# A change to a kernel

A Trainium2 kernel in raw Bass. Each change is traced through the code before it is run; then its result is given, and at the end why.

## The inputs

From the reference program:

~~~python
kernel_name = 'mk_lm_tower_d1_tok_ids768_r4_317f6e'
~~~

The reference program's inputs, by name, type and shape:

~~~text
x: int32 [16, 128]
mask_BS_i1_0: int32 [16, 128]
L0_tok_tok_table: float32 [30522, 192]
L0_tok_seg_table: float32 [2, 192]
L0_tok_pos_table: float32 [128, 192]
L0_tok_gamma: float32 [192]
L0_tok_beta: float32 [192]
L0_attn_qA: float32 [192, 48]
L0_attn_qB: float32 [48, 192]
L0_attn_kA: float32 [192, 48]
L0_attn_kB: float32 [48, 192]
L0_attn_vA: float32 [192, 48]
L0_attn_vB: float32 [48, 192]
L0_attn_o_w: float32 [192, 192]
L0_ffn_w_fc: float32 [768, 192]
L0_ffn_b_fc: float32 [768]
L0_ffn_w_proj: float32 [192, 768]
L0_ffn_b_proj: float32 [192]
L0_ffn_alpha_e: float32 [3]
L0_ffn_alpha_r: float32 [3]
~~~

## The kernel

This version passes the check below. Parts that the changes do not touch are left out, as marked.

~~~python
import concourse.bass as bass
from concourse import mybir
from contextlib import ExitStack
B, T, D = 16, 128, 192
HEADS, HD = 6, 32
# ... lines 6 to 11 stand in the diff
GROUP = 4
NG = B // GROUP
GT = GROUP * T
HC = HID // 128
EPS = 1e-5
MASKED = -1e30
SCALE = float(HD) ** -0.5
EMBEDS, RATIOS = (96, 144, 192), (2, 3, 4)
NC9 = len(EMBEDS) * len(RATIOS)
# ... lines 21 to 32 stand in the diff
        def sb(name, shape, dt=fp32):
            return ctx.enter_context(nc.sbuf_tensor(name, shape, dt))
        def sem(name):
            return ctx.enter_context(nc.semaphore(name))
        ids_sb = sb("ids_sb", [T, B], mybir.dt.int32)
        seg_i = sb("seg_i", [T, B], mybir.dt.int32)
        seg_f = sb("seg_f", [T, B])
        seg_rows = sb("seg_rows", [T, 2 * D])
        seg_diff = sb("seg_diff", [T, D])
# ... lines 42 to 63 stand in the diff
        ident = sb("ident", [128, 128])
        ident_b = sb("ident_b", [128, 128], bf16)
        causal = sb("causal", [128, T], bf16)
        half_neg = sb("half_neg", [T, 1])
        eps_sb = sb("eps_sb", [T, 1])
        H = sb("H", [T, B * D])
        seg_add = sb("seg_add", [T, D])
        emb_sum = sb("emb_sum", [T, D])
        bn = [sb(f"bn{k}", [T, 6]) for k in range(3)]
        mv = [sb(f"mv{k}", [T, 2]) for k in range(3)]
# ... lines 74 to 80 stand in the diff
        qkT = sb("qkT", [KH, 4 * T])
        vaug = sb("vaug", [T, B * HEADS * VW])
        smax = sb("smax", [T, HEADS])
        nmax = sb("nmax", [T, HEADS])
        p = sb("p", [T, HEADS * T])
        pT = sb("pT", [T, HEADS * T])
        rsum = sb("rsum", [T, HEADS])
# ... lines 88 to 95 stand in the diff
        ps_s = pb("ps_s", HPB)
        s_bank = [ps_s[:, j * PB:(j + 1) * PB] for j in range(HPB)]
        s_all = ps_s[:, :].rearrange("p (j n) -> p j n", j=HPB)[:, :, 0:2 * T]
        ps_w = [ps_qk, ps_v, *s_bank, ps_pv]
        ps_c = [ps_ow, ps_x]
        ps_h = [ps_x, *s_bank[:2]]
        ps_y = [ps_qk, ps_v, ps_pv, ps_ow]
        ids_in = sem("ids_in")
        emb_in = sem("emb_in")
        attn_in = sem("attn_in")
        rope_in = sem("rope_in")
        ffn_in = sem("ffn_in")
        tok_in = [sem(f"tok_in{b}") for b in range(B)]
        tok_rows = sem("tok_rows")
        pool_c = sem("pool_c")
# ... lines 111 to 117 stand in the diff
        emb_done = sem("emb_done")
        stats = [sem(f"stats{k}") for k in range(3)]
        rstd_done = [sem(f"rstd_done{k}") for k in range(3)]
        ve_done = [sem(f"ve_done{k}") for k in range(3)]
        bn_done = [sem(f"bn_done{k}") for k in range(3)]
        seg_added = sem("seg_added")
        emb_summed = sem("emb_summed")
        scaled = sem("scaled")
        h1_done = sem("h1_done")
        rope_parts = sem("rope_parts")
        smax_done = sem("smax_done")
# ... lines 129 to 134 stand in the diff
        qk_ps = sem("qk_ps")
        v_ps = sem("v_ps")
        v_done = sem("v_done")
        qk_done = sem("qk_done")
        qkT_ps = sem("qkT_ps")
        qkT_done = sem("qkT_done")
        s_ps = sem("s_ps")
        max_done = sem("max_done")
        p_done = sem("p_done")
        pT_ps = sem("pT_ps")
        pT_done = sem("pT_done")
        pv_ps = sem("pv_ps")
        o_done = sem("o_done")
# ... lines 148 to 160 stand in the diff
        def row(t, b):
            return t[:, bass.ts(b, D)]
        def pipeline(eng, step, after=None):
            for t in range(FIRST, STEADY[0]):
                step(t)
                if after:
                    after(t)
            with eng.Fori(STEADY[0], STEADY[1]) as t:
# ... lines 169 to 174 stand in the diff
            eng.wait_ge(sem, count)
        def is_row(t, d):
# ... lines 177 to 182 stand in the diff
            sp.dma_start(seg_i[:, :], seg).then_inc(emb_in, 16)
            sp.dma_start(seg_rows[:, :], seg_table.partition_broadcast(T)).then_inc(emb_in, 16)
            sp.dma_start(pos_sb[:, :], pos_table).then_inc(emb_in, 16)
            sp.dma_start(gamma_sb[:, :], gamma.partition_broadcast(T)).then_inc(emb_in, 16)
# ... lines 187 to 201 stand in the diff
            def gather(b):
                pool.indirect_dma_start(out=row(H, b), out_offset=None, in_=tok_table,
                                        in_offset=bass.IndirectOffsetOnAxis(ap=ids_sb[:, b:b + 1], axis=0))\
                    .then_inc(tok_in[b], 16)
            for b in range(AHEAD):
                gather(b)
# ... lines 208 to 214 stand in the diff
            pool.wait_ge(pool_c, 7)
            for m in (ident, ident_b):
                pool.affine_select(out=m[:, :], in_=m[:, :], compare_op=ALU.not_equal, fill=1.0, base=0,
# ... lines 218 to 224 stand in the diff
                pool.wait_ge(ve_done[k], b + 1)
# ... lines 226 to 258 stand in the diff
                pool.tensor_tensor(rows, rows, b1[:, :].unsqueeze(1).to_broadcast([T, GROUP, D]), ALU.add)\
                    .then_inc(res_done, 1)
        @block.scalar
        def _(act):
            act.dma_start(projA[:, :], qkvA).then_inc(attn_in, 16)
# ... lines 264 to 285 stand in the diff
                    act.copy(vaug[:, bass.ts(b, HEADS * VW)].rearrange("p (h e) -> p h e", e=VW)[:, :, 0:HD],
                             ps_v[:, 0:D].rearrange("p (h e) -> p h e", e=HD)).then_inc(v_done, 1)
                if is_row(t, LAG_S):
                    b = t - LAG_S
                    act.wait_ge(max_done, b + 1)
                    if later(t, LAG_S):
                        act.wait_ge(pT_ps, b)
                    for h in range(HEADS):
                        e = act.activation(p[:, h * T:(h + 1) * T],
                                           s_bank[h // 2][:, (h % 2) * T:(h % 2 + 1) * T],
                                           ACT.Exp, bias=nmax[:, h:h + 1], scale=SCALE)
                    e.then_inc(p_done, 1)
                if is_row(t, -LEAD_LN1):
                    b = t + LEAD_LN1
# ... lines 300 to 306 stand in the diff
                    if later(t):
                        act.wait_ge(s_ps, b)
                    act.copy(qkT[:, :], ps_qk[0:KH, 0:4 * T]).then_inc(qkT_done, 1)
                if is_row(t, LAG_S):
                    b = t - LAG_S
                    act.wait_ge(pT_ps, b + 1)
                    if later(t, LAG_S):
                        act.wait_ge(pv_ps, b)
                    act.copy(pT[:, :].rearrange("p (j n) -> p j n", j=HPB), s_all).then_inc(pT_done, 1)
                if is_row(t, LAG_PV):
                    b = t - LAG_PV
                    act.wait_ge(oT_ps, b + 1)
                    if later(t, LAG_PV):
                        act.wait_ge(ow_ps, b)
                    act.copy(oT[:, :], ps_pv[0:KH, 0:2 * T]).then_inc(oT_done, 1)
# ... lines 322 to 338 stand in the diff
        @block.vector
        def _(dve):
            dve.wait_ge(emb_in, 5 * 16)
            dve.tensor_copy(seg_f[:, :], seg_i[:, :]).then_inc(seg_done, 1)
# ... lines 343 to 348 stand in the diff
                wait_apart(dve, bn_done[k], b + 1)
                dve.bn_aggr(mv[k][:, :], bn[k][:, :]).then_inc(stats[k], 1)
            def normalize(k, b, dst, x, done):
# ... lines 352 to 377 stand in the diff
                    sp3 = sin_part[:, :].rearrange("p (h e) -> p h e", e=HD)
                    half = HD // 2
                    dve.wait_ge(qk_ps, b + 1)
                    if later(t, 0):
                        dve.wait_ge(qk_done, b)
                    dve.tensor_tensor(cos_part[:, :].rearrange("p (h e) -> p h e", e=HD), q3,
                                      cos_sb[:, :].unsqueeze(1).to_broadcast([T, 2 * HEADS, HD]), ALU.mult)\
                       .then_inc(rope_parts, 1)
                    dve.tensor_tensor(sp3[:, :, 0:half], q3[:, :, half:HD],
                                      sin_sb[:, 0:half].unsqueeze(1).to_broadcast([T, 2 * HEADS, half]),
                                      ALU.mult).then_inc(rope_parts, 1)
                    dve.tensor_tensor(sp3[:, :, half:HD], q3[:, :, 0:half],
                                      sin_sb[:, half:HD].unsqueeze(1).to_broadcast([T, 2 * HEADS, half]),
                                      ALU.mult).then_inc(rope_parts, 1)
                    dve.wait_ge(rope_parts, 3 * b + 3)
                    if later(t, 0):
                        dve.wait_ge(qkT_ps, b)
                    dve.tensor_tensor(qk[:, :], cos_part[:, :], sin_part[:, :], ALU.add).then_inc(qk_done, 1)
                if is_row(t, LAG_S):
                    b = t - LAG_S
# ... lines 398 to 402 left out
                    if later(t, LAG_S):
                        dve.wait_ge(p_done, b)
                    dve.tensor_scalar(nmax[:, :], smax[:, :], -SCALE, None, ALU.mult).then_inc(max_done, 1)
                if is_row(t, LAG_PV):
                    b = t - LAG_PV
                    pv3 = ps_pv[:, 0:HEADS * VW].rearrange("p (h e) -> p h e", e=VW)
                    dve.wait_ge(pv_ps, b + 1)
                    dve.reciprocal(rsum[:, :].unsqueeze(2), pv3[:, :, HD:VW]).then_inc(rsum_done, 1)
                    dve.wait_ge(rsum_done, b + 1)
                    if later(t, LAG_PV):
                        dve.wait_ge(oT_ps, b)
                    dve.tensor_tensor(o[:, :].rearrange("p (h e) -> p h e", e=HD), pv3[:, :, 0:HD],
                                      rsum[:, :].unsqueeze(2).to_broadcast([T, HEADS, HD]), ALU.mult)\
                       .then_inc(o_done, 1)
                if is_row(t, LAG_OW):
                    b = t - LAG_OW
                    dve.wait_ge(ow_ps, b + 1)
# ... lines 420 to 486 stand in the diff
                    if later(t, LAG_S):
                        pe.wait_ge(pT_done, b)
                    for c in range(2):
                        for j in range(HPB):
                            pe.matmul(s_bank[j][:, c * T:(c + 1) * T], ident_b[:, :], causal[:, :],
                                      start=True, stop=False)
                        for j in range(HPB):
                            part = slice(j * HD, (j + 1) * HD)
                            mm = pe.matmul(s_bank[j][:, c * T:(c + 1) * T], qkT[part, c * T:(c + 1) * T],
                                           qkT[part, (2 + c) * T:(3 + c) * T], start=False,
                                           stop=True)
                    mm.then_inc(s_ps, 1)
                if is_row(t, LAG_OW):
                    b = t - LAG_OW
                    pe.wait_ge(oT_done, b + 1)
                    if later(t, LAG_X2):
                        pe.wait_ge(x2T_done, b - 1)
                    elif later(t, LAG_OW):
                        pe.wait_ge(h1_done, b)
                    for c in range(2):
                        mm = pe.matmul(ps_ow[:, 0:D], oT[:, c * T:(c + 1) * T], wo_sb[:, c * D:(c + 1) * D],
                                       start=(c == 0), stop=(c == 1))
                    mm.then_inc(ow_ps, 1)
                if is_row(t, LAG_PV):
# ... lines 511 to 513 left out
                    if later(t, LAG_PV):
                        pe.wait_ge(oT_done, b)
                    for h in range(HEADS):
                        s = 2 * (h % HPB) + h // HPB
                        mm = pe.matmul(ps_pv[:, h * VW:(h + 1) * VW], pT[:, s * T:(s + 1) * T],
                                       vaug[:, bass.ds(b * (HEADS * VW) + h * VW, VW)], start=True, stop=True,
                                       skip_group_check=True)
                    mm.then_inc(pv_ps, 1)
                if is_row(t, 0):
                    b = t
                    pe.wait_ge(qk_done, b + 1)
                    for c in range(4):
                        mm = pe.transpose(ps_qk[0:KH, c * T:(c + 1) * T], qk[:, c * KH:(c + 1) * KH], ident[:, :])
                    mm.then_inc(qkT_ps, 1)
                if is_row(t, -LEAD_LN1):
                    b = t + LEAD_LN1
# ... lines 530 to 537 stand in the diff
                    pe.wait_ge(o_done, b + 1)
                    for c in range(2):
                        mm = pe.transpose(ps_pv[0:KH, c * T:(c + 1) * T], o[:, c * KH:(c + 1) * KH], ident[:, :])
                    mm.then_inc(oT_ps, 1)
                if is_row(t, LAG_X2):
                    b = t - LAG_X2
                    pe.wait_ge(x2_done, b + 1)
                    if not isinstance(b, int) or b + 1 < B:
# ... lines 546 to 553 stand in the diff
                    pe.wait_ge(p_done, b + 1)
                    for h in range(HEADS):
                        mm = pe.transpose(s_bank[h // 2][:, (h % 2) * T:(h % 2 + 1) * T],
                                          p[:, h * T:(h + 1) * T], ident[:, :])
                    mm.then_inc(pT_ps, 1)
            def coefficients(t):
                for n in COEF_STEPS.get(t, ()):
                    pe.wait_ge(mix_done, 2)
# ... lines 562 to 608 stand in the diff
    from concourse.bass_utils import run_bass_kernel_spmd
    a = {k: np.asarray(v) for k, v in inputs.items()}
    t = lambda k: a[k].T
    f = np.float32
    inv = f(1.0) / np.power(f(10000.0), np.arange(0, HD, 2, dtype=f) / f(HD))
    angle = np.outer(np.arange(T, dtype=f), inv).astype(f)
    cos, sin = np.cos(angle).astype(f), np.sin(angle).astype(f)
    arrays = {
        "ids": t("x"),
        "seg": t("mask_BS_i1_0"),
        "tok_table": a["L0_tok_tok_table"],
        "seg_table": a["L0_tok_seg_table"].reshape(-1),
# ... lines 621 to 636 stand in the diff
    }
    arrays = {k: np.ascontiguousarray(v) for k, v in arrays.items()}
    nc = bacc.Bacc("TRN2", target_bir_lowering=False, num_devices=1)
    args = [nc.dram_tensor(f"in_{k}", v.shape, mybir.dt.from_np(v.dtype), kind="ExternalInput").ap()
            for k, v in arrays.items()]
    out = nc.dram_tensor("out_0", (B, T, D), mybir.dt.float32, kind="ExternalOutput").ap()
# ... lines 643 to 645 left out
~~~

## The check

Each version is built for the chip and then run in the instruction-level simulator with its race detector on. The run must end, and the outputs must be finite and agree with the reference within bounds. A version can fail by a data race, a semaphore race, a deadlock, NaN or inf, wrong values, a read of memory that it has not written, or a refusal by the build. The simulator fills memory that was never written with NaN and refuses most reads of bytes that still belong to an earlier tile.

## Change 1, to the kernel above

~~~diff
--- before.py
+++ after.py
@@ -6,6 +6,8 @@
 RANK = 48
 HID = 768
 KH = D // 2
+KC = 2 * D // 128
+PARTS = [(k, 128, "hi") for k in range(KC)] + [(0, 128, "lo"), (1, D - 128, "lo")]
 HPB = HEADS // 2
 PB = 512
 VW = HD + 1
@@ -21,12 +23,18 @@
 LAG_S, LAG_PV, LAG_OW, LAG_X2 = 1, 2, 3, 4
 LEAD_EMB, LEAD_ST0, LEAD_LN0, LEAD_LN1 = 4, 3, 2, 1
 FIRST, LAST = -LEAD_EMB, B - 1 + LAG_X2
-COEF_STEPS = {0: range(0, 3), 1: range(3, 7), 2: range(7, 4 + HC + 1)}
-AHEAD = 3
+N0 = 2 * KC
+NCOEF = N0 + HC + 1
+COEF_STEPS = {0: range(0, 4), 1: range(4, 8), 2: range(8, NCOEF)}
+AHEAD = 4
+EARLY = 0
+SPLIT_STEPS = {B - LEAD_EMB: range(0, 4), B - LEAD_EMB + 1: range(4, N0 + 2),
+               B - LEAD_EMB + 2: range(N0 + 2, N0 + 4), B - LEAD_EMB + 3: range(N0 + 4, N0 + HC)}
 STEADY = (LAG_X2 + 1, B - LEAD_EMB)
+HID_STEP = B + LAG_S
 def lm_layer(nc, ids, seg, tok_table, seg_table, pos_table, gamma, beta, qkvA, qkvB, o_w,
              w_fc, b_fc, w_proj, b_proj, alpha_e, alpha_r, m_in, m_out, rope_cos, rope_sin, out):
-    fp32, bf16 = mybir.dt.float32, mybir.dt.bfloat16
+    fp32, bf16, f32r = mybir.dt.float32, mybir.dt.bfloat16, mybir.dt.float32r
     ALU, ACT, AX = mybir.AluOpType, mybir.ActivationFunctionType, mybir.AxisListType
     ctx = ExitStack()
     with ctx:
@@ -42,22 +50,22 @@
         pos_sb = sb("pos_sb", [T, D])
         gamma_sb = sb("gamma_sb", [T, D])
         beta_sb = sb("beta_sb", [T, D])
-        projA = sb("projA", [RANK, 3 * D])
+        projA = sb("projA", [RANK, 3 * 2 * D])
         projB = sb("projB", [RANK, 3 * D])
-        wqkv = sb("wqkv", [KH, 2 * 3 * D])
+        wqkv = {"hi": sb("wqkv_hi", [128, KC * 3 * D], f32r), "lo": sb("wqkv_lo", [128, 2 * 3 * D], f32r)}
         wo_sb = sb("wo_sb", [KH, 2 * D])
-        fc_raw = sb("fc_raw", [KH, 2 * HID])
-        w0 = sb("w0", [KH, 2 * HID])
-        proj_raw = sb("proj_raw", [128, HC * D])
+        w0 = sb("w0", [128, KC * HID])
+        w0_part = {"hi": sb("w0_hi", [128, KC * HID], f32r), "lo": sb("w0_lo", [128, 2 * HID], f32r)}
         w1 = sb("w1", [128, HC * D])
+        w1_parts = sb("w1_parts", [128, HC * 2 * D], f32r)
         bfc_sb = sb("bfc_sb", [128, HC])
         b0 = sb("b0", [128, HC])
         bproj_sb = sb("bproj_sb", [T, D])
         b1 = sb("b1", [T, D])
         alphas = sb("alphas", [NC9, 2])
-        m_in_sb = sb("m_in_sb", [NC9, D])
+        m_in_sb = sb("m_in_sb", [NC9, 2 * D])
         m_out_sb = sb("m_out_sb", [NC9, HID])
-        mix = sb("mix", [NC9, D + 1])
+        mix = sb("mix", [NC9, 2 * D + 1])
         ones9 = sb("ones9", [NC9, T])
         cos_sb = sb("cos_sb", [T, HD])
         sin_sb = sb("sin_sb", [T, HD])
@@ -74,7 +82,8 @@
         ve = [sb(f"ve{k}", [T, 1]) for k in range(3)]
         rstd = [sb(f"rstd{k}", [T, 1]) for k in range(3)]
         x1 = sb("x1", [T, D])
-        x1T = sb("x1T", [KH, 2 * T])
+        x1_parts = sb("x1_parts", [T, 2 * D])
+        x1T = sb("x1T", [128, KC * T], f32r)
         cos_part = sb("cos_part", [T, 2 * D])
         sin_part = sb("sin_part", [T, 2 * D])
         qk = sb("qk", [T, 2 * D])
@@ -88,8 +97,10 @@
         o = sb("o", [T, D])
         oT = sb("oT", [KH, 2 * T])
         x2 = sb("x2", [T, D])
-        x2T = sb("x2T", [KH, 2 * B * T])
-        hT = sb("hT", [128, HC * GT])
+        x2_parts = sb("x2_parts", [T, 2 * D])
+        x2T = sb("x2T", [128, KC * B * T], f32r)
+        h_act = [sb(f"h_act{k}", [128, GT]) for k in range(2)]
+        hT = {"hi": sb("hT_hi", [128, HC * GT], f32r), "lo": sb("hT_lo", [128, HC * GT], f32r)}
         def pb(name, banks=1):
             return ctx.enter_context(nc.psum_tensor(name, [128, banks * PB], fp32))
         ps_qk, ps_v, ps_pv, ps_ow, ps_x = (pb(f"ps_{n}")[:, :] for n in ("qk", "v", "pv", "ow", "x"))
@@ -111,7 +122,10 @@
         consts_done = sem("consts_done")
         seg_done = sem("seg_done")
         wqkv_ps = sem("wqkv_ps")
-        wqkv_done = sem("wqkv_done")
+        wqkv_hi = sem("wqkv_hi")
+        wqkv_lo = sem("wqkv_lo")
+        w_hi = sem("w_hi")
+        w_lo = sem("w_lo")
         mix_done = sem("mix_done")
         coef_ps = sem("coef_ps")
         coef_used = sem("coef_used")
@@ -129,6 +143,8 @@
         rsum_done = sem("rsum_done")
         norm0_done = sem("norm0_done")
         h0_done = sem("h0_done")
+        x1_norm = sem("x1_norm")
+        x1_hi = sem("x1_hi")
         x1_done = sem("x1_done")
         x1T_ps = sem("x1T_ps")
         x1T_done = sem("x1T_done")
@@ -148,13 +164,19 @@
         oT_ps = sem("oT_ps")
         oT_done = sem("oT_done")
         ow_ps = sem("ow_ps")
+        x2_norm = sem("x2_norm")
+        x2_hi = sem("x2_hi")
         x2_done = sem("x2_done")
         x2T_ps = sem("x2T_ps")
         x2T_done = sem("x2T_done")
         res_done = sem("res_done")
         h_ps = sem("h_ps")
         h_done = sem("h_done")
+        h_hi = sem("h_hi")
+        h_split = sem("h_split")
         h_used = sem("h_used")
+        row_ps = sem("row_ps")
+        half_added = sem("half_added")
         y_done = sem("y_done")
         stored = sem("stored")
         block = ctx.enter_context(nc.Block())
@@ -169,6 +191,8 @@
                 step(t)
             for t in range(STEADY[1], LAST + 1):
                 step(t)
+                if after:
+                    after(t)
         def wait_apart(eng, sem, count):
             if not isinstance(count, int):
                 eng.wait_ge(sem, 1)
@@ -177,6 +201,25 @@
             return not isinstance(t, int) or 0 <= t - d < B
         def later(t, d=0):
             return not isinstance(t, int) or t - d >= 1
+        def early(t):
+            return isinstance(t, int) and t < EARLY
+        def embed(eng, b):
+            eng.tensor_tensor(seg_add[:, :], seg_diff[:, :],
+                              seg_f[:, bass.ds(b, 1)].to_broadcast([T, D]), ALU.mult).then_inc(seg_added, 1)
+            wait_apart(eng, seg_added, b + 1)
+            eng.tensor_tensor(emb_sum[:, :], seg_add[:, :], pos_sb[:, :], ALU.add).then_inc(emb_summed, 1)
+            wait_apart(eng, emb_summed, b + 1)
+            eng.wait_ge(tok_rows, b + 1)
+            eng.tensor_tensor(row(H, b), row(H, b), emb_sum[:, :], ALU.add).then_inc(emb_done, 1)
+        def scale_shift(eng, b):
+            wait_apart(eng, norm0_done, b + 1)
+            eng.tensor_tensor(row(H, b), row(H, b), gamma_sb[:, :], ALU.mult).then_inc(scaled, 1)
+            wait_apart(eng, scaled, b + 1)
+            eng.tensor_tensor(row(H, b), row(H, b), beta_sb[:, :], ALU.add).then_inc(h0_done, 1)
+        def first_chunks(t):
+            return range(2 * (t - HID_STEP), 2 * (t - HID_STEP) + 2) if t >= HID_STEP else ()
+        def chunk0(k, half):
+            return slice(k * HID + half * HID // 2, k * HID + (half + 1) * HID // 2)
         @block.sync
         def _(sp):
             sp.dma_start(ids_sb[:, :], ids).then_inc(ids_in, 16)
@@ -187,15 +230,28 @@
             sp.dma_start(beta_sb[:, :], beta.partition_broadcast(T)).then_inc(emb_in, 16)
             sp.dma_start(cos_sb[:, :], rope_cos).then_inc(rope_in, 16)
             sp.dma_start(sin_sb[:, :], rope_sin).then_inc(rope_in, 16)
+            sp.dma_start(alphas[:, 0:1], alpha_e).then_inc(ffn_in, 16)
+            sp.dma_start(alphas[:, 1:2], alpha_r).then_inc(ffn_in, 16)
+            sp.dma_start(m_in_sb[:, :], m_in).then_inc(ffn_in, 16)
+            sp.dma_start(m_out_sb[:, :], m_out).then_inc(ffn_in, 16)
+            sp.dma_start(bfc_sb[:, :], b_fc).then_inc(ffn_in, 16)
+            sp.dma_start(bproj_sb[:, :], b_proj.partition_broadcast(T)).then_inc(ffn_in, 16)
+            sp.dma_start(w0[:, :].rearrange("p (k n) -> p k n", k=KC),
+                         w_fc.rearrange("(k p) n -> p k n", p=128)).then_inc(ffn_in, 16)
+            sp.dma_start(w1[:, :].rearrange("p (c n) -> p c n", c=HC),
+                         w_proj.rearrange("(c p) n -> p c n", p=128)).then_inc(ffn_in, 16)
             for b in range(B):
                 sp.wait_ge(tok_in[b], 16)
                 sp.sem_inc(tok_rows, 1)
-            with sp.Fori(0, NG) as g:
+            with sp.Fori(0, NG - 1) as g:
                 sp.wait_ge(y_done, g * GROUP + GROUP)
                 sp.dma_start(out[bass.ts(g, GROUP), :, :].rearrange("b t d -> t b d"),
                              H[:, bass.ts(g, GROUP * D)].rearrange("t (b d) -> t b d", d=D))\
                   .then_inc(stored, 16)
-            sp.wait_ge(stored, 16 * NG)
+            for b in range(B - GROUP, B):
+                sp.wait_ge(y_done, b + 1)
+                sp.dma_start(out[b, :, :], row(H, b)).then_inc(stored, 16)
+            sp.wait_ge(stored, 16 * (NG - 1 + GROUP))
         @block.gpsimd
         def _(pool):
             pool.wait_ge(ids_in, 16)
@@ -208,7 +264,7 @@
             pool.memset(ident[:, :], 0.0).then_inc(pool_c, 1)
             pool.memset(ident_b[:, :], 0.0).then_inc(pool_c, 1)
             pool.memset(causal[:, :], 0.0).then_inc(pool_c, 1)
-            pool.memset(vaug[:, :], 1.0).then_inc(pool_c, 1)
+            pool.memset(vaug[:, :].rearrange("p (n e) -> p n e", e=VW)[:, :, HD:VW], 1.0).then_inc(pool_c, 1)
             pool.memset(half_neg[:, :], -0.5).then_inc(pool_c, 1)
             pool.memset(eps_sb[:, :], EPS).then_inc(pool_c, 1)
             pool.memset(ones9[:, :], 1.0).then_inc(pool_c, 1)
@@ -218,7 +274,6 @@
                                    pattern=[[-1, 128]], channel_multiplier=1).then_inc(consts_done, 1)
             pool.affine_select(out=causal[:, :], in_=causal[:, :], compare_op=ALU.is_ge, fill=MASKED, base=0,
                                pattern=[[-1, T]], channel_multiplier=1).then_inc(consts_done, 1)
-            pool.wait_ge(seg_done, 3)
             def inv_std(k, b):
                 wait_apart(pool, stats[k], b + 1)
                 pool.tensor_tensor(ve[k][:, :], mv[k][:, 1:2], eps_sb[:, :], ALU.add).then_inc(ve_done[k], 1)
@@ -226,33 +281,34 @@
                 pool.tensor_tensor(rstd[k][:, :], ve[k][:, :], half_neg[:, :], ALU.pow)\
                     .then_inc(rstd_done[k], 1)
             def step(t):
-                if is_row(t, -LEAD_LN0):
-                    b = t + LEAD_LN0
-                    wait_apart(pool, norm0_done, b + 1)
-                    pool.tensor_tensor(row(H, b), row(H, b), gamma_sb[:, :], ALU.mult).then_inc(scaled, 1)
-                    wait_apart(pool, scaled, b + 1)
-                    pool.tensor_tensor(row(H, b), row(H, b), beta_sb[:, :], ALU.add).then_inc(h0_done, 1)
+                if is_row(t, -LEAD_LN0) and not early(t):
+                    scale_shift(pool, t + LEAD_LN0)
                 if is_row(t, -LEAD_ST0):
                     inv_std(0, t + LEAD_ST0)
-                if is_row(t, -LEAD_EMB):
-                    b = t + LEAD_EMB
-                    pool.tensor_tensor(seg_add[:, :], seg_diff[:, :],
-                                       seg_f[:, bass.ds(b, 1)].to_broadcast([T, D]), ALU.mult)\
-                        .then_inc(seg_added, 1)
-                    wait_apart(pool, seg_added, b + 1)
-                    pool.tensor_tensor(emb_sum[:, :], seg_add[:, :], pos_sb[:, :], ALU.add)\
-                        .then_inc(emb_summed, 1)
-                    wait_apart(pool, emb_summed, b + 1)
-                    pool.wait_ge(tok_rows, b + 1)
-                    pool.tensor_tensor(row(H, b), row(H, b), emb_sum[:, :], ALU.add).then_inc(emb_done, 1)
+                if is_row(t, -LEAD_EMB) and not early(t):
+                    if isinstance(t, int) and t == EARLY:
+                        pool.wait_ge(emb_done, t + LEAD_EMB)
+                    embed(pool, t + LEAD_EMB)
                 if is_row(t, LAG_OW):
                     inv_std(2, t - LAG_OW)
                 if is_row(t, -LEAD_LN0):
                     inv_std(1, t + LEAD_LN0)
-            def more_rows(t):
-                for b in range(AHEAD + (t - FIRST) * 2, min(AHEAD + (t - FIRST) * 2 + 2, B)):
+            def between(t):
+                begin = AHEAD + (t - FIRST if t < 0 else -FIRST + 2 * t)
+                for b in range(begin, min(begin + (1 if t < 0 else 2), B)):
                     gather(b)
-            pipeline(pool, step, more_rows)
+                for n in SPLIT_STEPS.get(t, ()):
+                    pool.wait_ge(w_hi, n + 1)
+                    if n < 4:
+                        w, rows = chunk0(n // 2, n % 2), 128 if n < 2 else D - 128
+                        pool.tensor_tensor(w0_part["lo"][0:rows, w], w0[0:rows, w],
+                                           w0_part["hi"][0:rows, w].bitcast(fp32), ALU.subtract).then_inc(w_lo, 1)
+                    elif n >= N0:
+                        m = n - N0
+                        pool.tensor_tensor(w1_parts[:, (2 * m + 1) * D:(2 * m + 2) * D], w1[:, m * D:(m + 1) * D],
+                                           w1_parts[:, 2 * m * D:(2 * m + 1) * D].bitcast(fp32), ALU.subtract)\
+                            .then_inc(w_lo, 1)
+            pipeline(pool, step, between)
             with pool.Fori(0, NG) as g:
                 wait_apart(pool, x2_done, g * GROUP + GROUP)
                 rows = H[:, bass.ts(g, GROUP * D)].rearrange("t (b d) -> t b d", d=D)
@@ -264,22 +320,25 @@
             act.dma_start(projB[:, :], qkvB).then_inc(attn_in, 16)
             act.dma_start(wo_sb[:, :].rearrange("p (c n) -> p c n", c=2),
                           o_w.rearrange("(c p) n -> p c n", p=KH)).then_inc(attn_in, 16)
-            act.dma_start(alphas[:, 0:1], alpha_e).then_inc(ffn_in, 16)
-            act.dma_start(alphas[:, 1:2], alpha_r).then_inc(ffn_in, 16)
-            act.dma_start(m_in_sb[:, :], m_in).then_inc(ffn_in, 16)
-            act.dma_start(m_out_sb[:, :], m_out).then_inc(ffn_in, 16)
-            act.dma_start(fc_raw[:, :].rearrange("p (c n) -> p c n", c=2),
-                          w_fc.rearrange("(c p) n -> p c n", p=KH)).then_inc(ffn_in, 16)
-            act.dma_start(proj_raw[:, :].rearrange("p (c n) -> p c n", c=HC),
-                          w_proj.rearrange("(c p) n -> p c n", p=128)).then_inc(ffn_in, 16)
-            act.dma_start(bfc_sb[:, :], b_fc).then_inc(ffn_in, 16)
-            act.dma_start(bproj_sb[:, :], b_proj.partition_broadcast(T)).then_inc(ffn_in, 16)
-            for n in range(6):
+            for n in range(2 * KC):
+                w = slice(n // 2 * 3 * D + n % 2 * 2 * D, n // 2 * 3 * D + (2 + n % 2) * D)
                 act.wait_ge(wqkv_ps, n + 1)
-                c, j = n % 2, n // 2
-                act.copy(wqkv[:, c * 3 * D + j * D:c * 3 * D + (j + 1) * D], ps_w[n][0:KH, 0:D])\
-                   .then_inc(wqkv_done, 1)
+                act.copy(wqkv["hi"][:, w], ps_w[n][:, 0:(2 - n % 2) * D]).then_inc(wqkv_hi, 1)
+            def high_part(dst, x):
+                return act.copy(dst[:, 0:D].bitcast(f32r), x[:, :])
             def step(t):
+                if is_row(t, LAG_X2):
+                    b = t - LAG_X2
+                    act.wait_ge(x2_norm, b + 1)
+                    if later(t, LAG_X2):
+                        act.wait_ge(x2T_ps, b)
+                    high_part(x2_parts, x2).then_inc(x2_hi, 1)
+                if is_row(t, -LEAD_LN1):
+                    b = t + LEAD_LN1
+                    act.wait_ge(x1_norm, b + 1)
+                    if later(t, -LEAD_LN1):
+                        act.wait_ge(x1T_ps, b)
+                    high_part(x1_parts, x1).then_inc(x1_hi, 1)
                 if is_row(t, 0):
                     b = t
                     act.wait_ge(v_ps, b + 1)
@@ -300,7 +359,7 @@
                     act.wait_ge(x1T_ps, b + 1)
                     if later(t, -LEAD_LN1):
                         act.wait_ge(qk_ps, b)
-                    act.copy(x1T[:, :], ps_v[0:KH, 0:2 * T]).then_inc(x1T_done, 1)
+                    act.copy(x1T[:, :], ps_v[:, 0:KC * T]).then_inc(x1T_done, 1)
                 if is_row(t, 0):
                     b = t
                     act.wait_ge(qkT_ps, b + 1)
@@ -322,17 +381,27 @@
                 if is_row(t, LAG_X2):
                     b = t - LAG_X2
                     act.wait_ge(x2T_ps, b + 1)
-                    act.copy(x2T[:, :].rearrange("p (c n) -> p c n", c=2)[:, :, bass.ts(b, T)],
-                             ps_ow[0:KH, 0:2 * T].rearrange("p (c n) -> p c n", c=2)).then_inc(x2T_done, 1)
-            pipeline(act, step)
+                    act.copy(x2T[:, :].rearrange("p (k n) -> p k n", k=KC)[:, :, bass.ts(b, T)],
+                             ps_ow[:, 0:KC * T].rearrange("p (k n) -> p k n", k=KC)).then_inc(x2T_done, 1)
             def gelu(g, m):
                 act.wait_ge(h_ps, g * HC + m + 1)
-                if later(g, 0):
-                    act.wait_ge(h_used, (g - 1) * HC + m + 1)
-                act.activation(hT[:, m * GT:(m + 1) * GT], ps_h[m % 3][:, :], ACT.Gelu_apprx_tanh,
+                if m >= 2 or later(g, 0):
+                    act.wait_ge(h_split, g * HC + m - 1)
+                act.activation(h_act[m % 2][:, :], ps_h[m % 3][:, :], ACT.Gelu_apprx_tanh,
                                bias=b0[:, m:m + 1]).then_inc(h_done, 1)
-            for m in range(HC):
-                gelu(0, m)
+            def between(t):
+                for n in SPLIT_STEPS.get(t, ()):
+                    act.wait_ge(coef_used, NCOEF)
+                    if n < N0:
+                        w = chunk0(n // 2, n % 2)
+                        act.copy(w0_part["hi"][:, w], w0[:, w]).then_inc(w_hi, 1)
+                    else:
+                        m = n - N0
+                        act.copy(w1_parts[:, 2 * m * D:(2 * m + 1) * D], w1[:, m * D:(m + 1) * D])\
+                           .then_inc(w_hi, 1)
+                for m in first_chunks(t):
+                    gelu(0, m)
+            pipeline(act, step, between)
             with act.Fori(1, NG) as g:
                 for m in range(HC):
                     gelu(g, m)
@@ -343,6 +412,12 @@
             dve.tensor_tensor(pos_sb[:, :], pos_sb[:, :], seg_rows[:, 0:D], ALU.add).then_inc(seg_done, 1)
             dve.tensor_tensor(seg_diff[:, :], seg_rows[:, D:2 * D], seg_rows[:, 0:D], ALU.subtract)\
                .then_inc(seg_done, 1)
+            for n in range(4):
+                rows = slice(0, 128 if n < 2 else D - 128)
+                w = slice(n // 2 * 3 * D + n % 2 * 2 * D, n // 2 * 3 * D + (2 + n % 2) * D)
+                dve.wait_ge(wqkv_hi, n + 1)
+                dve.tensor_tensor(wqkv["lo"][rows, w], ps_w[n][rows, 0:(2 - n % 2) * D],
+                                  wqkv["hi"][rows, w].bitcast(fp32), ALU.subtract).then_inc(wqkv_lo, 1)
             dve.wait_ge(rope_in, 2 * 16)
             def layer_stats(k, b, x):
                 dve.bn_stats(bn[k][:, :], x).then_inc(bn_done[k], 1)
@@ -352,26 +427,35 @@
                 dve.wait_ge(rstd_done[k], b + 1)
                 dve.tensor_scalar(dst, x, mv[k][:, 0:1], rstd[k][:, 0:1], ALU.subtract, ALU.mult)\
                    .then_inc(done, 1)
+            def low_part(dst, x, hi, b):
+                dve.wait_ge(hi, b + 1)
+                return dve.tensor_tensor(dst[:, D:2 * D].bitcast(f32r), x[:, :], dst[:, 0:D], ALU.subtract)
             def step(t):
                 if is_row(t, -LEAD_LN0):
                     b = t + LEAD_LN0
                     normalize(0, b, row(H, b), row(H, b), norm0_done)
+                    if early(t):
+                        scale_shift(dve, b)
                 if is_row(t, LAG_X2):
                     b = t - LAG_X2
-                    if later(t, LAG_X2):
-                        dve.wait_ge(x2T_ps, b)
-                    normalize(2, b, x2[:, :], row(H, b), x2_done)
+                    normalize(2, b, x2[:, :], row(H, b), x2_norm)
                 if is_row(t, -LEAD_LN1):
                     b = t + LEAD_LN1
-                    if later(t, -LEAD_LN1):
-                        dve.wait_ge(x1T_ps, b)
-                    normalize(1, b, x1[:, :], row(H, b), x1_done)
+                    normalize(1, b, x1[:, :], row(H, b), x1_norm)
+                if is_row(t, -LEAD_EMB) and early(t):
+                    embed(dve, t + LEAD_EMB)
                 if is_row(t, -LEAD_ST0):
                     b = t + LEAD_ST0
                     wait_apart(dve, emb_done, b + 1)
                     if later(t, -LEAD_ST0):
                         dve.wait_ge(norm0_done, b)
                     layer_stats(0, b, row(H, b))
+                if is_row(t, LAG_X2):
+                    b = t - LAG_X2
+                    low_part(x2_parts, x2, x2_hi, b).then_inc(x2_done, 1)
+                if is_row(t, -LEAD_LN1):
+                    b = t + LEAD_LN1
+                    low_part(x1_parts, x1, x1_hi, b).then_inc(x1_done, 1)
                 if is_row(t, 0):
                     b = t
                     q3 = ps_qk[:, 0:2 * D].rearrange("p (h e) -> p h e", e=HD)
@@ -420,67 +504,96 @@
                     dve.tensor_tensor(row(H, b), row(H, b), ps_ow[:, 0:D], ALU.add).then_inc(h1_done, 1)
                     wait_apart(dve, h1_done, b + 1)
                     if later(t, LAG_OW):
-                        dve.wait_ge(x2_done, b)
+                        dve.wait_ge(x2_norm, b)
                     layer_stats(2, b, row(H, b))
                 if is_row(t, -LEAD_LN0):
                     b = t + LEAD_LN0
                     wait_apart(dve, h0_done, b + 1)
                     if later(t, -LEAD_LN0):
-                        dve.wait_ge(x1_done, b)
+                        dve.wait_ge(x1_norm, b)
                     layer_stats(1, b, row(H, b))
             def mix_weights(t):
-                if t == FIRST:
+                if t == -1:
                     dve.wait_ge(ffn_in, 8 * 16)
-                    dve.tensor_scalar(mix[:, 0:D], m_in_sb[:, :], alphas[:, 0:1], alphas[:, 1:2],
+                    dve.tensor_scalar(mix[:, 0:2 * D], m_in_sb[:, :], alphas[:, 0:1], alphas[:, 1:2],
                                       ALU.mult, ALU.mult).then_inc(mix_done, 1)
-                    dve.tensor_tensor(mix[:, D:D + 1], alphas[:, 0:1], alphas[:, 1:2], ALU.mult)\
+                    dve.tensor_tensor(mix[:, 2 * D:2 * D + 1], alphas[:, 0:1], alphas[:, 1:2], ALU.mult)\
                        .then_inc(mix_done, 1)
                 for n in COEF_STEPS.get(t, ()):
                     dve.wait_ge(coef_ps, n + 1)
                     src = ps_c[n % 2]
-                    if n < 4:
-                        w = slice(n * HID // 2, (n + 1) * HID // 2)
-                        dve.tensor_tensor(w0[:, w], fc_raw[:, w], src[0:KH, 0:HID // 2], ALU.mult)\
+                    if n < N0:
+                        w = chunk0(n // 2, n % 2)
+                        dve.tensor_tensor(w0[:, w], w0[:, w], src[:, 0:HID // 2], ALU.mult)\
                            .then_inc(coef_used, 1)
-                    elif n < 4 + HC:
-                        m = n - 4
+                    elif n < N0 + HC:
+                        m = n - N0
                         w = slice(m * D, (m + 1) * D)
-                        dve.tensor_tensor(w1[:, w], proj_raw[:, w], src[:, 0:D], ALU.mult)
+                        dve.tensor_tensor(w1[:, w], w1[:, w], src[:, 0:D], ALU.mult)
                         dve.tensor_tensor(b0[:, m:m + 1], bfc_sb[:, m:m + 1], src[:, D:D + 1], ALU.mult)\
                            .then_inc(coef_used, 1)
                     else:
                         dve.tensor_tensor(b1[:, :], bproj_sb[:, :], src[:, 0:D], ALU.mult)\
                            .then_inc(coef_used, 1)
-            pipeline(dve, step, mix_weights)
-            with dve.Fori(0, NG) as g:
+            def split_hidden(g, m):
+                w, x = slice(m * GT, (m + 1) * GT), h_act[m % 2][:, :]
+                dve.wait_ge(h_done, g * HC + m + 1)
+                if later(g, 0):
+                    dve.wait_ge(h_used, (g - 1) * HC + m + 1)
+                dve.tensor_copy(hT["hi"][:, w], x).then_inc(h_hi, 1)
+                dve.wait_ge(h_hi, g * HC + m + 1)
+                dve.tensor_tensor(hT["lo"][:, w], x, hT["hi"][:, w].bitcast(fp32), ALU.subtract)\
+                   .then_inc(h_split, 1)
+            def between(t):
+                mix_weights(t)
+                for m in first_chunks(t):
+                    split_hidden(0, m)
+            pipeline(dve, step, between)
+            def residual(g, r):
+                x = row(H, g * GROUP + r)
+                dve.tensor_tensor(x, x, ps_y[r][:, 0:D], ALU.add).then_inc(half_added, 1)
+                dve.wait_ge(half_added, g * GROUP + r + 1)
+                dve.tensor_tensor(x, x, ps_y[r][:, D:2 * D], ALU.add).then_inc(y_done, 1)
+            with dve.Fori(0, NG - 1) as g:
+                for m in range(HC):
+                    split_hidden(g + 1, m)
                 dve.wait_ge(h_used, g * HC + HC)
                 dve.wait_ge(res_done, g + 1)
                 for r in range(GROUP):
-                    x = H[:, bass.ds(g * (GROUP * D) + r * D, D)]
-                    dve.tensor_tensor(x, x, ps_y[r][:, 0:D], ALU.add).then_inc(y_done, 1)
+                    residual(g, r)
+            dve.wait_ge(res_done, NG)
+            for r in range(GROUP):
+                dve.wait_ge(row_ps, r + 1)
+                residual(NG - 1, r)
         @block.tensor
         def _(pe):
             pe.wait_ge(attn_in, 3 * 16)
-            for n in range(6):
-                c, j = n % 2, n // 2
-                pe.matmul(ps_w[n][0:KH, 0:D], projA[:, j * D + c * KH:j * D + (c + 1) * KH],
-                          projB[:, j * D:(j + 1) * D], start=True, stop=True).then_inc(wqkv_ps, 1)
+            for n in range(2 * KC):
+                k = n // 2
+                for i, j in enumerate((0, 1) if n % 2 == 0 else (2,)):
+                    mm = pe.matmul(ps_w[n][:, i * D:(i + 1) * D],
+                                   projA[:, j * 2 * D + k * 128:j * 2 * D + (k + 1) * 128],
+                                   projB[:, j * D:(j + 1) * D], start=True, stop=True)
+                mm.then_inc(wqkv_ps, 1)
             pe.wait_ge(consts_done, 3)
-            pe.wait_ge(wqkv_done, 6)
+            pe.wait_ge(wqkv_hi, 2 * KC)
+            pe.wait_ge(wqkv_lo, 4)
+            def split_matmul(dst, lhsT, rhs):
+                for i, (k, rows, part) in enumerate(PARTS):
+                    mm = pe.matmul(dst, lhsT(k, rows, part), rhs(k, rows, part), start=(i == 0),
+                                   stop=(i == len(PARTS) - 1))
+                return mm
             def step(t):
                 if is_row(t, 0):
                     b = t
                     pe.wait_ge(x1T_done, b + 1)
-                    for c in range(2):
-                        mm = pe.matmul(ps_v[:, 0:D], x1T[:, c * T:(c + 1) * T],
-                                       wqkv[:, c * 3 * D + 2 * D:(c + 1) * 3 * D], start=(c == 0), stop=(c == 1))
-                    mm.then_inc(v_ps, 1)
+                    x1_chunk = lambda k, rows, part: x1T[0:rows, k * T:(k + 1) * T]
+                    split_matmul(ps_v[:, 0:D], x1_chunk, lambda k, rows, part:
+                                 wqkv[part][0:rows, (3 * k + 2) * D:(3 * k + 3) * D]).then_inc(v_ps, 1)
                     if later(t, 0):
                         pe.wait_ge(qkT_done, b)
-                    for c in range(2):
-                        mm = pe.matmul(ps_qk[:, 0:2 * D], x1T[:, c * T:(c + 1) * T],
-                                       wqkv[:, c * 3 * D:c * 3 * D + 2 * D], start=(c == 0), stop=(c == 1))
-                    mm.then_inc(qk_ps, 1)
+                    split_matmul(ps_qk[:, 0:2 * D], x1_chunk, lambda k, rows, part:
+                                 wqkv[part][0:rows, 3 * k * D:(3 * k + 2) * D]).then_inc(qk_ps, 1)
                 if is_row(t, LAG_S):
                     b = t - LAG_S
                     pe.wait_ge(qkT_done, b + 1)
@@ -530,8 +643,9 @@
                     pe.wait_ge(x1_done, b + 1)
                     if later(t, -LEAD_LN1):
                         pe.wait_ge(v_done, b)
-                    for c in range(2):
-                        mm = pe.transpose(ps_v[0:KH, c * T:(c + 1) * T], x1[:, c * KH:(c + 1) * KH], ident[:, :])
+                    for k in range(KC):
+                        mm = pe.transpose(ps_v[:, k * T:(k + 1) * T], x1_parts[:, k * 128:(k + 1) * 128],
+                                          ident[:, :])
                     mm.then_inc(x1T_ps, 1)
                 if is_row(t, LAG_PV):
                     b = t - LAG_PV
@@ -546,8 +660,9 @@
                         pe.wait_ge(h1_done, b + 2)
                     else:
                         pe.wait_ge(x2T_done, b)
-                    for c in range(2):
-                        mm = pe.transpose(ps_ow[0:KH, c * T:(c + 1) * T], x2[:, c * KH:(c + 1) * KH], ident[:, :])
+                    for k in range(KC):
+                        mm = pe.transpose(ps_ow[:, k * T:(k + 1) * T], x2_parts[:, k * 128:(k + 1) * 128],
+                                          ident[:, :])
                     mm.then_inc(x2T_ps, 1)
                 if is_row(t, LAG_S):
                     b = t - LAG_S
@@ -562,47 +677,59 @@
                     if n >= 2:
                         pe.wait_ge(coef_used, n - 1)
                     dst = ps_c[n % 2]
-                    if n < 4:
-                        c, k, w = n // 2, n % 2, HID // 2
-                        mm = pe.matmul(dst[0:KH, 0:w], mix[:, c * KH:(c + 1) * KH],
-                                       m_out_sb[:, k * w:(k + 1) * w], start=True, stop=True)
-                    elif n < 4 + HC:
-                        m = n - 4
-                        mm = pe.matmul(dst[:, 0:D + 1], m_out_sb[:, m * 128:(m + 1) * 128], mix[:, :],
+                    if n < N0:
+                        k, half = n // 2, n % 2
+                        mm = pe.matmul(dst[:, 0:HID // 2], mix[:, k * 128:(k + 1) * 128],
+                                       m_out_sb[:, half * HID // 2:(half + 1) * HID // 2], start=True, stop=True)
+                    elif n < N0 + HC:
+                        m = n - N0
+                        mm = pe.matmul(dst[:, 0:D + 1], m_out_sb[:, m * 128:(m + 1) * 128], mix[:, D:2 * D + 1],
                                        start=True, stop=True)
                     else:
                         mm = pe.matmul(dst[:, 0:D], ones9[:, :], mix[:, 0:D], start=True, stop=True)
                     mm.then_inc(coef_ps, 1)
                 if t == LAG_OW - 1:
-                    pe.wait_ge(coef_used, 4 + HC + 1)
-            pipeline(pe, step, coefficients)
-            pe.wait_ge(x2T_done, B)
+                    pe.wait_ge(coef_used, NCOEF)
             def hidden(g, m, n):
                 if not isinstance(n, int) or n >= 3:
                     pe.wait_ge(h_done, n - 2)
-                for c in range(2):
-                    mm = pe.matmul(ps_h[m % 3][:, :], w0[:, c * HID + m * 128:c * HID + (m + 1) * 128],
-                                   x2T[:, bass.ds(g * GT + c * (B * T), GT)], start=(c == 0), stop=(c == 1))
-                mm.then_inc(h_ps, 1)
-            def result(g, m):
-                pe.wait_ge(h_done, g * HC + m + 1)
-                if m == 0 and later(g, 0):
-                    pe.wait_ge(y_done, g * GROUP)
-                for r in range(GROUP):
-                    mm = pe.matmul(ps_y[r][:, 0:D], hT[:, m * GT + r * T:m * GT + (r + 1) * T],
-                                   w1[:, m * D:(m + 1) * D], start=(m == 0), stop=(m == HC - 1))
-                mm.then_inc(h_used, 1)
-            for m in range(HC):
-                hidden(0, m, m)
+                split_matmul(ps_h[m % 3][:, :],
+                             lambda k, rows, part: w0_part[part][0:rows, k * HID + m * 128:k * HID + (m + 1) * 128],
+                             lambda k, rows, part: x2T[0:rows, bass.ds(g * GT + k * (B * T), GT)])\
+                    .then_inc(h_ps, 1)
+            def result(g, m, rows=range(GROUP)):
+                for r in rows:
+                    if m == 0 and later(g, 0):
+                        pe.wait_ge(y_done, (g - 1) * GROUP + r + 1)
+                    w = slice(m * GT + r * T, m * GT + (r + 1) * T)
+                    pe.matmul(ps_y[r][:, 0:2 * D], hT["hi"][:, w], w1_parts[:, 2 * m * D:(2 * m + 2) * D],
+                              start=(m == 0), stop=(m == HC - 1), skip_group_check=True)
+                    mm = pe.matmul(ps_y[r][:, 0:D], hT["lo"][:, w], w1_parts[:, 2 * m * D:(2 * m + 1) * D],
+                                   start=False, stop=(m == HC - 1), skip_group_check=True)
+                return mm
+            def between(t):
+                coefficients(t)
+                if t == HID_STEP:
+                    pe.wait_ge(w_hi, N0 + HC)
+                    pe.wait_ge(w_lo, 4 + HC)
+                for m in first_chunks(t):
+                    hidden(0, m, m)
+            pipeline(pe, step, between)
+            pe.wait_ge(x2T_done, B)
             def overlapped(g):
                 for m in range(HC):
                     hidden(g + 1, m, (g + 1) * HC + m)
-                    result(g, m)
+                    pe.wait_ge(h_split, g * HC + m + 1)
+                    result(g, m).then_inc(h_used, 1)
             overlapped(0)
             with pe.Fori(1, NG - 1) as g:
                 overlapped(g)
-            for m in range(HC):
-                result(NG - 1, m)
+            for r in range(GROUP):
+                for m in range(HC):
+                    if r == 0:
+                        pe.wait_ge(h_split, (NG - 1) * HC + m + 1)
+                    mm = result(NG - 1, m, [r])
+                mm.then_inc(row_ps, 1)
 def kernel(**inputs):
     import numpy as np
     import concourse.bacc as bacc
@@ -621,16 +748,16 @@
         "pos_table": a["L0_tok_pos_table"][:T],
         "gamma": a["L0_tok_gamma"],
         "beta": a["L0_tok_beta"],
-        "qkvA": np.concatenate([t("L0_attn_qA"), t("L0_attn_kA"), t("L0_attn_vA")], axis=1),
+        "qkvA": np.concatenate([t(f"L0_attn_{w}A") for w in "qqkkvv"], axis=1),
         "qkvB": np.concatenate([a["L0_attn_qB"], a["L0_attn_kB"], a["L0_attn_vB"]], axis=1),
         "o_w": a["L0_attn_o_w"],
-        "w_fc": t("L0_ffn_w_fc"),
+        "w_fc": np.concatenate([t("L0_ffn_w_fc")] * 2, axis=0),
         "b_fc": a["L0_ffn_b_fc"].reshape(HC, 128).T,
         "w_proj": t("L0_ffn_w_proj"),
         "b_proj": a["L0_ffn_b_proj"],
         "alpha_e": np.repeat(a["L0_ffn_alpha_e"], len(RATIOS))[:, None],
         "alpha_r": np.tile(a["L0_ffn_alpha_r"], len(EMBEDS))[:, None],
-        "m_in": np.array([[d < e for d in range(D)] for e in EMBEDS for _ in RATIOS], dtype=f),
+        "m_in": np.array([[d % D < e for d in range(2 * D)] for e in EMBEDS for _ in RATIOS], dtype=f),
         "m_out": np.array([[h < r * e for h in range(HID)] for e in EMBEDS for r in RATIOS], dtype=f),
         "rope_cos": np.concatenate([cos, cos], axis=1),
         "rope_sin": np.concatenate([-sin, sin], axis=1),
~~~

### Trace

1. The diff in order.
 - Constants: KC = 3, PARTS of five products, N0 = 6, NCOEF = 13, AHEAD = 4, EARLY = 0, SPLIT_STEPS at t = 12..15, HID_STEP = 17.
 - Buffers: wqkv, w0_part, w1_parts, x1T, x2T, hT become float32r; x1_parts, x2_parts, h_act are new; w0 and w1 are scaled in place.
 - Semaphores: wqkv_hi/lo, w_hi/lo, x1_norm/x1_hi, x2_norm/x2_hi, h_hi, h_split, row_ps, half_added.
 - `pipeline` calls `after` in the tail too.
 - SP: ffn loads and the last four rows stored singly. Pool: memset of the vaug ones column, lagged gathers, low weight parts.
 - ACT: high parts, gelu into h_act. DVE: low parts, split_hidden, residual in two halves. PE: split matmuls, chunks inside the tail, last group by row.
 - Host: qkvA doubled, w_fc doubled, m_in doubled.

2. Layout. The K axis is 384 = x_hi (0..191) then x_lo (192..383), in three chunks of 128. Chunks "hi" give (hi+lo)·W_hi. "lo" products use chunk 0 (128 rows) and chunk 1 rows 0..63, which is x_hi·W_lo. The algebra is complete but for x_lo·W_lo. qkvA has per j `j * 2 * D + k * 128`, matching "qqkkvv".

3. SBUF bytes per partition, new version. wqkv hi 6912, lo 4608; w0 9216, hi 9216, lo 6144; w1 4608; w1_parts 9216; x2T 3·16·128·4 = 24576; hT 2·6·512·4 = 24576; h_act 4096; H 12288; vaug 16·6·33·4 = 12672; projA 4608, projB 2304; the others (p, pT, causal, m_out, seg and similar) near 38 KB. The total is around 170 KB, under 208 KiB.

4. Setup weights. ps_w = [ps_qk, ps_v, s0, s1, s2, ps_pv]; n = 0..5 use one bank each. Even n writes 384 columns in two closed groups, each starting at once and finishing; the second start clears bits only. Is ps_w[4] (k=2, q and k) copied by ACT hi and not DVE? DVE does n < 4, with rows 0..63 for n = 2,3. ACT copy n+1 and DVE read of bank n: DVE waits wqkv_hi n+1, so the bank is not shared at that time. PE waits for both counts before step. All six wqkv_hi columns: n even slice k·576..+384, odd k·576+384..+192. Covered.

5. Could DVE deadlock before the pipeline? It waits emb_in, then wqkv_hi from ACT, from PE, from attn_in. PE needs nothing from DVE there. Closed. Pool no longer waits `seg_done, 3`. With EARLY = 0, pool embed at t = -4 reads seg_diff, seg_f, pos_sb written by DVE. `early(t)` is t < 0, so t = -4..-1 are early and embed runs on DVE for b = 0..3. At t == 0 Pool executes `pool.wait_ge(emb_done, 4)`. emb_done 4 comes after DVE's embed(3), which is after the seg writes. The Pool thus sees them.

6. DVE order in the early steps. At t = -4: embed(dve, 0): seg_add mult reads seg_diff and seg_f, written just before by DVE. What wait covers it? The printed DVE lines show no seg_done wait beyond the elided ones, but the lines shown after seg_diff are the wqkv loop: `dve.wait_ge(wqkv_hi...)`, and `dve.wait_ge(rope_in, 2*16)`. None waits on seg_done. Four DVE tensor_tensor instructions (wqkv lo) lie between seg_diff and the embed. The Trainium skill's Vector engine page says one intervening DVE op removes the stale read seen on silicon, yet a same-engine dependency otherwise needs a semaphore. Is the race detector content? The passing code gives evidence: `wait_apart` skips something for int counts.

7. `wait_apart` body: `if not isinstance(count, int): eng.wait_ge(sem, 1)` then `return`-like lines hidden partly; the hunk context shows `eng.wait_ge(sem, 1)` and, from the first listing, a following `eng.wait_ge(sem, count)`. So for a register count it waits twice, for an int it waits once. So same-engine waits are written out for these dependencies: bn_done, seg_added, rope_parts, rsum_done, h1_done. Yet the passing code has `mix` written and `w0` written with no DVE reader, so neither offers a same-engine pair without a wait. The hidden question is whether embed at t = -4 is ordered after seg_done.

8. A later wait may imply completion. The embed at t = -4 follows `wait_ge(wqkv_hi, 4)`, from ACT, unrelated to DVE. wqkv_lo is not waited by DVE. At t = -4 is_row(t,-LEAD_EMB) holds for b = 0, and DVE items before it: -LEAD_LN0 gives b = -2, none; LN1 none. So the first instruction after the loop is the mult reading seg_diff, and seg_f. Nothing waits on seg_done. seg_done's only consumer was `pool.wait_ge(seg_done, 3)`, removed.

9. Does EARLY = 0 really make this path live? FIRST = -4, `isinstance(t, int) and t < EARLY` is true for -4. `pipeline` calls step(t) with ints from -4 to 4. So DVE reads seg_diff with no wait. The mult is in a deep pipeline, and DVE is in-order; a race detector that treats same-engine operands as needing a semaphore would flag it. Whether in-order DVE with four intervening ops is accepted is the doubt: the skill states ops are held by the DRAIN but gives no visibility fence. Hidden DVE lines 343 to 348 in the original are printed by the diff as context (pos_sb, seg_diff, rope_in wait, layer_stats), so no seg_done wait is concealed there.

10. More same-engine DVE pairs. `scale_shift(dve, b)`: waits norm0_done, scaled. low_part: reads x2 written by DVE normalize; waits x2_hi, which ACT raises after x2_norm, so ordered. w0 scaled in place: each column range once, no DVE reader. mix written and read by PE. residual: second add waits half_added; the first add reads H written by res_done Pool. split_hidden: tensor_tensor waits h_hi. pos_sb in-place add, read by embed's second op, only after seg_added; that count is raised by an op later on DVE's in-order queue, so its completion implies the older ones. The seg_diff read lacks even that.

11. WAR pairs. seg_add rewritten at b+1 by DVE after emb_summed b was waited. emb_sum at b+1 against the H add of b: no emb_done wait in embed, but layer_stats(0, b) waits `emb_done, b + 1` on DVE, at t+1 after embed at t+1? At t = -3, embed(1) precedes stats of b = 0, so emb_sum write of row 1 follows the H add of row 0 with only seg_added 2 waited, which completes later in the in-order queue. That is an implied completion. Pool at t = 0: seg_added etc. counts continue at 5.

12. Other engines. Gathers: AHEAD 4, then one per step for t = -4..-1 (rows 4..7), then two from t = 0 (8,9), to 14,15 at t = 3. Row 4 embeds at t = 0. tok_rows fine. HID_STEP: t = 17,18,19 give chunks 0..5; ps_h = ps_x, s0, s1. At t = 17 the last scores row 15 was at t = 16; pT copy at t = 16 by ACT. PE at t = 17, hidden(0,1) into s0 needs ACT's pT_done 16: PE's PV step at t = 17 (hidden lines) awaits pT_done 16. h_done wait for n ≥ 3. Gelu m ≥ 2 waits h_split m-1. x2T rows 0..3 read at t = 17 are written by t = 7; PE waits x2T_done through OW steps. Result group 0 reuses ps_qk, ps_v, ps_pv, ps_ow after x2T_done 16. y_done per row guards the restart; DVE does split_hidden(g+1) for all m before the residual of g, needing h_used (g-1)·6+m+1... for g+1: g·6+m+1, produced by result(g,m) with h_split g·6+m+1: no cycle.

13. The start of result: the 384-wide start clears the bank, then hT_lo accumulates onto columns 0..191. Correct. float32r transposes of x1_parts, read as fp32, and output fp32: legal. w0 writes to "lo" rows on Pool are float32r, in SBUF.

14. Weighing. The dataflow and counts of the rest close. The one open item is the seg_diff read at t = -4 on DVE after an unwaited DVE write: `seg_done` now has no waiter at all. Other DVE pairs all carry a wait, such as `dve.wait_ge(rope_parts, 3 * b + 3)`, the sign that the detector demands it. The write and the read are on every schedule, so the forecast is a data race on seg_f or seg_diff, with doubt only about the in-order queue being taken as order.

Verdict before the run: it fails with a data race (chance of passing: 30 in 100).

### Result

The version failed with a data race.

~~~text
RaceCondition: Single-core race (core 0)
READ(seg_diff) without proper synchronization with prior op WRITE(seg_diff) which is DVE instruction #3, but this READ is only synchronized with DVE instructions through #0.
Prior Instruction I-898 : DVE TensorTensor out=[dt.float32@seg_diff_set:[[192, 128], [1, 192]]] in=[dt.float32@seg_rows_set+192:[[384, 128], [1, 192]], dt.float32@seg_rows_set:[[384, 128], [1, 192]]] op=AluOpType.subtract  update:S[seg_done]++1
Current Instruction I-908 : DVE TensorTensor wait:S[rope_in]>=32 out=[dt.float32@seg_add_set:[[192, 128], [1, 192]]] in=[dt.float32@seg_diff_set:[[192, 128], [1, 192]], dt.float32@seg_f_set:[[16, 128], [0, 192]]] op=AluOpType.mult  update:S[seg_added]++1
~~~

## Trying a fix

Step 8 found this: instruction #3 is the `seg_diff` subtract, and I-908 is the multiply of the first `embed(dve, 0)`, preceded only by `rope_in`>=32, hence "through #0". DVE needs its own wait for all three `seg_done` increments; placed here, it also covers `seg_f` and `pos_sb`.

~~~diff
--- before.py
+++ after.py
@@ -419,4 +419,5 @@
                 dve.tensor_tensor(wqkv["lo"][rows, w], ps_w[n][rows, 0:(2 - n % 2) * D],
                                   wqkv["hi"][rows, w].bitcast(fp32), ALU.subtract).then_inc(wqkv_lo, 1)
+            dve.wait_ge(seg_done, 3)
             dve.wait_ge(rope_in, 2 * 16)
             def layer_stats(k, b, x):
~~~

Three setup instructions each raise `seg_done` by 1 before the wait, so 3 is reachable and no other engine is needed. Pool inherits the order through `emb_done` at 4. The reuse of `emb_sum` between early rows rests on `seg_added`, raised by a later DVE instruction. The message's "through #0" suggests that such a prefix counts. The risk is a second fault in the split or tail code, which the run never reached. Chance of passing: 77 in 100.

The patched version passed the check.

The run confirms that waiting for three `seg_done` increments closes the race and that no second fault stops the patched version in the simulator; it was not run on a chip. The patch cures the fault and gives up no part of the change. One word in the cause is false: "preceded only by `rope_in`>=32". DVE also waits there on `emb_in` and `wqkv_hi`; neither reports a DVE completion.

## Why change 1 failed

The rule is that a DVE read of what DVE wrote needs an explicit drain or a wait that implies the writer's completion: on the writer itself, on a later DVE compute instruction, or on another engine's increment that is ordered after the write. The message applies it, and the Vector engine page of the Trainium skill agrees that the DRAIN does not make a same-engine read-after-write safe. Before the change only Pool read the finished `seg_f`, `seg_diff` and `pos_sb`, behind `pool.wait_ge(seg_done, 3)`.

A chip is likely unharmed: four `tensor_tensor` instructions lie between write and read, and that page reports that one intervening DVE op removed the stale read in the pairs measured. That is no guarantee for this pair.

The trace in hindsight. Step 8 decided it. Step 5 is false where it says "With EARLY = 0, pool embed at t = -4 reads seg_diff"; with `t < EARLY` true there, DVE runs it, as the same step then says. Step 7 is false where it says that lines of `wait_apart` are "hidden partly": the diff and the first listing together print all of it, and it has no `return`. Step 12 rested on left-out lines for `pT_done` 16 before PV. The first result settles the doubt of step 9: four intervening operations do not count as order for the checker. Step 14 left `seg_f or seg_diff` open; the message names `seg_diff`, though `seg_f` was equally unwaited. The patched version passed, which agrees with the implied completions of steps 10 and 11: a wait on a later DVE instruction covered the earlier ones.

To carry over. When work moves from one engine to the engine that produced its inputs and the old consumer's wait is deleted, check that some wait before the new read implies that the write has completed. A wait on the writer's semaphore or on that of a later DVE compute instruction does. A wait on a DMA or ACT semaphore does so only where that increment is itself ordered after the write, as `x2_hi` is after `x2_norm`; `emb_in`, `wqkv_hi` and `rope_in` are not ordered after the `seg_diff` write.
